# A change to a kernel

A Trainium2 kernel in raw Bass. Each change is traced through the code before it is run; then its result is given, and at the end why.

## The inputs

From the reference program:

~~~python
kernel_name = 'mk_vit_tower_postln_d1_tok_img1024_r4_62faad'
~~~

The reference program's inputs, by name, type and shape:

~~~text
x: float32 [64, 3, 96, 96]
L0_tok_g1: float32 [768]
L0_tok_b1: float32 [768]
L0_tok_W_mlp: float32 [768, 256]
L0_tok_b_mlp: float32 [256]
L0_tok_g2: float32 [256]
L0_tok_b2: float32 [256]
L0_attn_ln0_w: float32 [256]
L0_attn_ln0_b: float32 [256]
L0_attn_ln1_w: float32 [4, 256]
L0_attn_ln1_b: float32 [4, 256]
L0_attn_ln2_w: float32 [4, 256]
L0_attn_ln2_b: float32 [4, 256]
L0_attn_time_decay: float32 [4, 256]
L0_attn_time_first: float32 [4, 256]
L0_attn_tmk: float32 [4, 256]
L0_attn_tmv: float32 [4, 256]
L0_attn_tmr: float32 [4, 256]
L0_attn_Wk: float32 [4, 256, 256]
L0_attn_Wv: float32 [4, 256, 256]
L0_attn_Wr: float32 [4, 256, 256]
L0_attn_Wo: float32 [4, 256, 256]
L0_attn_cmk: float32 [4, 256]
L0_attn_cmr: float32 [4, 256]
L0_attn_Wck: float32 [4, 1024, 256]
L0_attn_Wcv: float32 [4, 256, 1024]
L0_attn_Wcr: float32 [4, 256, 256]
L0_ffn_ln1_g: float32 [256]
L0_ffn_ln1_b: float32 [256]
L0_ffn_Wqkv: float32 [256, 768]
L0_ffn_Wproj: float32 [256, 256]
L0_ffn_ln2_g: float32 [256]
L0_ffn_ln2_b: float32 [256]
L0_ffn_Wgate: float32 [256, 8]
L0_ffn_W1: float32 [8, 256, 1024]
L0_ffn_b1: float32 [8, 1024]
L0_ffn_W2: float32 [8, 1024, 256]
L0_ffn_b2: float32 [8, 256]
~~~

## The kernel

This version passes the check below. Parts that the changes do not touch are left out, as marked.

~~~python
from contextlib import ExitStack
import concourse.bass as bass
from concourse import mybir
P = 128
D = 256
NB = D // P
IMAGES, T = 64, 36
N = IMAGES * T
CHUNKS = 4
CI = IMAGES // CHUNKS
CT = CI * T
HALF = CT // 2
TILES = [(0, 128), (128, 128), (256, 128), (384, 128), (512, 64)]
NT = len(TILES)
GROUPS = [(0, 1), (2, 3), (4,)]
LAYERS = 4
FF = 1024
FB = FF // P
PATCH = 768
KP = PATCH // P
# ... lines 21 to 25 left out
F16 = mybir.dt.float16
# ... lines 27 to 29 left out
class Made:
    def __init__(self, sem, per, steps=CHUNKS, ahead=1):
        self.sem, self.per, self.steps, self.ahead = sem, per, steps, ahead
    def at(self, step, j=None):
        layer, c = step
        j = self.per if j is None else j
        if isinstance(layer, int):
            return self.per * (self.steps * layer + c + self.ahead) + j
        return layer * (self.steps * self.per) + (self.per * (c + self.ahead) + j)
def later(step, k):
    return step[0], step[1] + k
def bass_vit_tower(nc, t, out):
    with ExitStack() as ctx:
        def sb(name, shape, dt=F32):
            return ctx.enter_context(nc.sbuf_tensor(name, shape, dt))
        X = sb("X", [P, CHUNKS * NT, D])
# ... lines 46 to 57 stand in the diff
    EPS_TOK, EPS_0 = -1e-05, 1e-05
    with ExitStack() as ctx:
        def sb(name, shape, dt=F32):
            return ctx.enter_context(nc.sbuf_tensor("tok_" + name, shape, dt))
        used = []
        def sem(name):
            used.append(ctx.enter_context(nc.semaphore("tok_" + name)))
            return used[-1]
# ... lines 66 to 87 left out
        carrier = sem("carrier")
# ... lines 89 to 117 left out
        with nc.Block() as block:
# ... lines 119 to 237 left out
            def _(pe):
# ... lines 239 to 249 left out
                with nc.tensor.Fori(0, CHUNKS // pair) as n:
                    for c in range(pair):
                        pe.wait_ge(p_in[c], n * 48 + 48)
                        for i, (first, r) in enumerate(TILES):
                            pe.wait_ge(y_made, n * (pair * NT) + (c * NT + 1))
                            for k in range(KP):
                                a = nc.tensor.matmul(psY[0:r, i, 0:D], pT[c][:, k, first:first + r], W[:, k, :],
                                                     start=(k == 0), stop=(k == KP - 1))
                            a.then_inc(y_ready, 1)
# ... lines 259 to 264 stand in the diff
        def psum(name, shape):
            return ctx.enter_context(nc.psum_tensor("rw_" + name, shape, F32))
        def sem(name):
            return ctx.enter_context(nc.semaphore("rw_" + name))
        def made(name, per, ahead=1):
            return Made(sem(name), per, ahead=ahead)
        NPK = 11
        LN1W, LN1B, TMK, TMV, TMR, DECAY, FIRST, LN2W, LN2B, CMK, CMR = range(NPK)
        pk = sb("pk", [P, LAYERS, NPK, NB])
        pkv_a = sb("pkv_a", [P, 1, 5, NB])
        pkv_b = sb("pkv_b", [P, 1, 2, NB])
        pks_1 = sb("pks_1", [P, 1, 2, NB])
# ... lines 277 to 283 stand in the diff
        bs2 = sb("bs2", [P, NT, 6])
# ... lines 285 to 291 left out
        h1 = sb("h1", [P, NB, CT])
# ... lines 293 to 299 stand in the diff
        reset = sb("reset", [P, CP])
        wd = sb("wd", [P, NB, CP])
        PP = sb("PP", [P, NB, CP])
        E = sb("E", [P, 3, NB, CP])
# ... lines 304 to 307 left out
        relu = sb("relu", [P, 2, CT])
        kf = sb("kf", [P, FB, CT])
        tr = sb("tr", [P, NT, D])
        kv = sb("kv", [P, NT, D])
        ps_mat = psum("ps_mat", [P, 4, 512])
        ps_t = psum("ps_t", [P, 2, 512])
        ps_tok = psum("ps_tok", [P, 2, 512])
        pk_in = sem("pk_in")
        carrier = sem("carrier")
        pk_made = sem("pk_made")
# ... lines 318 to 324 stand in the diff
        pkb_copied = sem("pkb_copied")
        pk1_copied = sem("pk1_copied")
        pk2_copied = sem("pk2_copied")
        t1_ready = made("t1_ready", len(GROUPS))
# ... lines 329 to 331 left out
        ck_ready = made("ck_ready", FB)
        cr_ready = made("cr_ready", NT)
        cv_ready = made("cv_ready", NT)
        t1_out = made("t1_out", 2 * len(GROUPS))
        t2_out = made("t2_out", 2 * len(GROUPS))
        a_out = made("a_out", 6)
# ... lines 338 to 343 stand in the diff
        st1 = made("st1", 1)
# ... lines 345 to 352 left out
        mixb = made("mixb", 4)
# ... lines 354 to 364 left out
        yr_made = made("yr_made", 1)
        ys_made = made("ys_made", 1)
        sigmoid = made("sigmoid", len(GROUPS))
        gated = made("gated", len(GROUPS))
        res2 = made("res2", len(GROUPS), 2)
        ve1 = made("ve1", 1)
        ve2 = made("ve2", 1)
        rs1_made = made("rs1_made", 1)
        rs2_made = made("rs2_made", 1)
        def credit(eng, *sems):
            for s in sems:
                eng.sem_inc(s.sem, s.ahead * s.per)
# ... lines 377 to 386 left out
        with nc.Block() as block:
            @block.sync
            def _(sp):
                nc.sync.dma_start(pk[:], t["rwkv_vec"]).then_inc(pk_in, 16)
                def load(dst, name, layer, sem_in):
                    src = t[name][layer:layer + 1] if isinstance(layer, int) else t[name][bass.ds(layer, 1)]
                    nc.sync.dma_start(dst, src.rearrange("l p n -> p (l n)")).then_inc(sem_in, 16)
                def flat(w):
# ... lines 395 to 417 stand in the diff
                nc.gpsimd.memset(resets(K[:]), NEVER).then_inc(zeroed, 1)
# ... lines 419 to 422 left out
                nc.gpsimd.memset(mv1[:], 1.0).then_inc(zeroed, 1)
                nc.gpsimd.memset(mv2[:], 1.0).then_inc(zeroed, 1)
                pool.wait_ge(zeroed, 7)
                nc.gpsimd.memset(reset[:].rearrange("p (n t) -> p n t", t=TP)[:, :, 0:1], 2 * NEVER).then_inc(zeroed, 1)
                credit(pool, ve1, ve2, rs1_made, rs2_made, sigmoid, gated, res2)
                def root(mv, vr_, rs_, stats, ve, done, step):
                    pool.wait_ge(stats.sem, stats.at(step))
                    pool.sem_inc(carrier, 1)
                    nc.gpsimd.tensor_scalar(vr_, mv[:, :, 1], 1.0, EPS, ALU.mult, ALU.add).then_inc(ve.sem, 1)
                    pool.wait_ge(ve.sem, ve.at(step))
                    nc.gpsimd.tensor_tensor(rs_, vr_, half_neg[:, 0:NT], ALU.pow).then_inc(done.sem, 1)
# ... lines 434 to 443 stand in the diff
                        of = slice(tiles[0], tiles[-1] + 1)
                        pool.wait_ge(cr_out.sem, cr_out.at(s, tiles[-1] + 1))
                        pool.sem_inc(carrier, 1)
                        nc.gpsimd.tensor_scalar(tr[0:r, of, :], tr[0:r, of, :], 0.5, 0.5, ALU.mult, ALU.add
                                                ).then_inc(sigmoid.sem, 1)
                    for q, tiles in enumerate(GROUPS):
                        r = TILES[tiles[0]][1]
                        of = slice(tiles[0], tiles[-1] + 1)
                        x = X[0:r, NT * s[1] + tiles[0]:NT * s[1] + tiles[-1] + 1, :]
                        pool.wait_ge(sigmoid.sem, sigmoid.at(s, q + 1))
                        pool.wait_ge(cv_out.sem, cv_out.at(s, tiles[-1] + 1))
                        nc.gpsimd.tensor_tensor(kv[0:r, of, :], tr[0:r, of, :], kv[0:r, of, :], ALU.mult).then_inc(gated.sem, 1)
                        pool.wait_ge(gated.sem, gated.at(s, q + 1))
# ... lines 457 to 465 left out
            def _(pe):
# ... lines 467 to 483 left out
                def t1(s, first=False):
                    def free(q):
                        if first:
                            if s[1] == 1 or q == 2:
                                wait(t1_out, (0, s[1] - 1) if q < 2 else s, 6 if q < 2 else 2)
                        elif q < 2:
                            wait(t2_out, later(s, -2), 2 * q + 4)
                        else:
                            wait(t1_out, s, 2)
                    transposes(xn1, xn1_made, t1_ready, lambda q: (q + 1) % 2, free, s)
# ... lines 494 to 502 left out
                def channel_major(dst_pair, w, x):
                    for h in range(2):
                        for b in range(NB):
                            a = nc.tensor.matmul(ps_mat[:, 2 * dst_pair + h, 0:HALF], w(b),
                                                 x(b)[:, h * HALF:(h + 1) * HALF], start=(b == 0), stop=(b == NB - 1))
                    return a
                def keys(s, js, after_ck):
                    for j in js:
                        stream, m = divmod(j, 2)
# ... lines 512 to 518 left out
                def bank_of(s, kind, i):
                    return (3 * NT * s[1] + kind * NT + i) % 2
                def free_tok(s, kind, i):
                    users = (res1, cr_out, cv_out)
                    n = kind * NT + i - 2
                    if n < 0:
                        wait(cv_out, later(s, -1), n + NT + 1)
                    else:
                        wait(users[n // NT], s, n % NT + 1)
                def output(s):
                    wait(ys_made, s)
                    for i, (first, r) in enumerate(TILES):
                        free_tok(s, 0, i)
                        for b in range(NB):
                            a = nc.tensor.matmul(ps_tok[0:r, bank_of(s, 0, i), 0:D], ys[:, b, first:first + r], Wo[:, b, :],
# ... lines 534 to 540 stand in the diff
                        elif has(s, 1):
# ... lines 542 to 555 stand in the diff
                    wait(ck_sq, s)
                    for i, (first, r) in enumerate(TILES):
                        free_tok(s, 2, i)
                        for m in range(FB):
                            a = nc.tensor.matmul(ps_tok[0:r, bank_of(s, 2, i), 0:D], kf[:, m, first:first + r],
                                                 Wcv[:, m, :], start=(m == 0), stop=(m == FB - 1))
                        a.then_inc(cv_ready.sem, 1)
                def weights(sem_in, s):
                    if s[1] % CHUNKS == 0:
                        layer = s[0] + s[1] // CHUNKS
                        pe.wait_ge(sem_in, layer * 16 + 16)
                def step(s):
                    weights(wo_in, s)
                    output(s)
                    if has(s, 1):
                        weights(wa_in, later(s, 1))
                        keys(later(s, 1), range(4), later(s, -1))
                    t2(s)
                    if has(s, 1):
# ... lines 575 to 581 stand in the diff
                    weights(wcv_in, s)
                    channel_values(s)
                t1((0, 0), True)
# ... lines 585 to 589 left out
                        step((l, c))
                for c in range(CHUNKS):
# ... lines 592 to 605 stand in the diff
                        first = TILES[tiles[0]][0]
                        wait(ready, s, q + 1)
                        for b in range(NB):
# ... lines 609 to 620 stand in the diff
                    wait(mixb, later(s, -1))
                    evict(t2_ready, h2, pks_2, pk2_copied, t2_out, lambda q: q % 2, s, s[0])
                def images(ap):
                    return ap.rearrange("p h (n t) -> p h n t", t=T)
                def keys(s, js):
                    wait(ys_made, later(s, -1))
                    for j in js:
                        stream, m = divmod(j, 2)
                        wait(a_ready, s, j + 1)
                        src = images(ps_mat[:, 2 * (j % 2):2 * (j % 2) + 2, 0:HALF])
                        dst = tok((K, V, R)[stream], m).rearrange("p (h n) t -> p h n t", h=2)
# ... lines 632 to 635 left out
                        a.then_inc(a_out.sem, 1)
                def exponentials(s, b):
                    for e in range(3):
# ... lines 639 to 643 left out
                            a = nc.scalar.activation(x, x, ACT.Tanh, scale=-0.5)
                        a.then_inc(e_out.sem, 1)
                def channel_keys(s, ms):
                    for m in ms:
                        wait(ck_ready, s, m + 1)
                        wait(ck_sq, (s[0], s[1]), m - 1) if m >= 2 else wait(ck_sq, later(s, -1), FB - 1 + m)
                        dst = relu[:, m % 2, :].rearrange("p (h n) -> p h n", h=2)
                        nc.scalar.activation(dst, ps_mat[:, 2 * (m % 2):2 * (m % 2) + 2, 0:HALF], ACT.Relu
                                             ).then_inc(ck_relu.sem, 1)
                        wait(ck_relu, s, m + 1)
                        if m == 0:
                            wait(cv_ready, later(s, -1))
                        nc.scalar.activation(kf[:, m, :], relu[:, m % 2, :], ACT.Square).then_inc(ck_sq.sem, 1)
                def channel_gate(s):
                    wait(res2, later(s, -1))
                    for i, (_, r) in enumerate(TILES):
                        wait(cr_ready, s, i + 1)
                        nc.scalar.activation(tr[0:r, i, :], ps_tok[0:r, (3 * NT * s[1] + NT + i) % 2, 0:D], ACT.Tanh,
                                             scale=0.5).then_inc(cr_out.sem, 1)
                def channel_values(s):
                    for i, (_, r) in enumerate(TILES):
# ... lines 665 to 678 stand in the diff
                    channel_keys(s, (2, 3))
                    if has(s, 1):
# ... lines 681 to 693 left out
                for c in range(CHUNKS):
                    step((LAYERS - 1, c))
            @block.vector
# ... lines 697 to 703 stand in the diff
                nc.vector.tensor_scalar(pk[:, :, DECAY, :], pk[:, :, DECAY, :], -1.0, None, ALU.mult).then_inc(pk_made, 1)
                nc.vector.tensor_scalar(pk[:, :, TMK:TMR + 1, :], pk[:, :, TMK:TMR + 1, :], -1.0, None, ALU.add
# ... lines 706 to 728 left out
                def statistics1(s):
                    def ready(i):
# ... lines 731 to 750 left out
                def mix(h, pack, k, dst, b, done):
                    nc.vector.scalar_tensor_tensor(out=dst, in0=dh[:, b, :], scalar=pack[:, 0, k, b:b + 1], in1=h[:, b, :],
                                                   op0=ALU.mult, op1=ALU.add).then_inc(done.sem, 1)
                def one(buf, layer, a, z):
                    return buf[:, layer:layer + 1, a:z, :] if isinstance(layer, int) else buf[:, bass.ds(layer, 1), a:z, :]
                def mix_a(s):
                    if s[1] % CHUNKS == 0:
                        layer = s[0] + s[1] // CHUNKS
# ... lines 759 to 761 left out
                        dve.wait_ge(pka_copied, layer * 3 + 1)
# ... lines 763 to 765 left out
                    if not (isinstance(s[0], int) and CHUNKS * s[0] + s[1] < 2):
                        wait(mixb, later(s, -2))
                    differences(s, h1, t1_out, dh1)
                    wait(a_ready, later(s, -1))
                    for stream in range(3):
                        for b in range(NB):
                            mix(h1, pkv_a, stream, xa[:, stream, b, :], b, mixa)
                def mix_b(s):
                    if s[1] == 0:
# ... lines 775 to 784 stand in the diff
                    dve.wait_ge(pka_copied, layer * 3 + 3)
                    for b in range(NB):
                        wait(a_out, s, b + 1)
                        nc.vector.tensor_tensor_scan(PP[:, b, :], wd[:, b, :], K[:, b, :], 0.0, ALU.add, ALU.max
                                                     ).then_inc(pp_made.sem, 1)
                    for b in range(NB):
                        wait(pp_made, s, b + 1)
                        nc.vector.scalar_tensor_tensor(out=tok(E[:, 0], b), in0=before(PP, b), scalar=w(b), in1=tok(PP, b),
                                                       op0=ALU.add, op1=ALU.subtract).then_inc(ex_made.sem, 1)
                        nc.vector.tensor_tensor(tok(E[:, 1], b), tok(K, b), tok(PP, b), ALU.subtract).then_inc(ex_made.sem, 1)
                        nc.vector.scalar_tensor_tensor(out=tok(E[:, 2], b), in0=tok(K, b), scalar=u(b), in1=before(PP, b),
                                                       op0=ALU.add, op1=ALU.subtract).then_inc(ex_made.sem, 1)
# ... lines 797 to 850 left out
def attention(nc, t, X, H0, gate, src_i, exp_in, ident, half_neg):
    EPS = 1e-05
    HEADS, HD = 16, 16
    HB = HEADS // NB
    REP = 3
    HG = [(b, h, min(REP, HB - h)) for b in range(NB) for h in range(0, HB, REP)]
    NG = len(HG)
    RK = REP * T
    VC = HD + 1
    PAIRS = CI // 2
    SECOND = 64
    BOTH = SECOND + T
# ... lines 863 to 866 left out
    with ExitStack() as ctx:
        def sb(name, shape, dt=F32):
            return ctx.enter_context(nc.sbuf_tensor("at_" + name, shape, dt))
        def psum(name, shape, dt=F32):
            return ctx.enter_context(nc.psum_tensor("at_" + name, shape, dt))
        def made(name, per):
            return Made(ctx.enter_context(nc.semaphore("at_" + name)), per, 1)
        def sem(name):
            return ctx.enter_context(nc.semaphore("at_" + name))
# ... lines 876 to 880 left out
        row = sb("row", [P, 2, D])
# ... lines 882 to 895 left out
        h1 = sb("h1", [P, NB, CT])
        h2 = sb("h2", [P, NB, CT])
# ... lines 898 to 909 left out
        H2 = sb("H2", [P, NT, D])
# ... lines 911 to 914 left out
        spare = sb("spare", [P, 2, NT])
# ... lines 916 to 928 left out
        upto_tile = sb("upto_tile", [P, E, NT])
        counts = sb("counts", [P, E])
        before_tile = sb("before_tile", [P, E, NT])
        before = sb("before", [P, E, NT], BF16)
# ... lines 933 to 936 left out
        dst = sb("dst", [P, 2, NT])
        src = sb("src", [P, 2, NT])
# ... lines 939 to 947 left out
        ps_mT = ps_st[:, 448:512].bitcast(BF16)
        ps_oT = ps_x[:, 128:128 + 2 * BOTH]
        ps_pos = ps_a[:, 0, 0:E * NT]
        w_in = sem("w_in")
        h2_made = sem("h2_made")
        h2_scaled = made("h2_scaled", NT)
        const = sem("const")
        carrier = sem("carrier")
        zero = sem("zero")
# ... lines 957 to 973 left out
        t1_ready = made("t1_ready", len(GROUPS))
# ... lines 975 to 984 left out
        t1_out = made("t1_out", 2 * len(GROUPS))
# ... lines 986 to 988 left out
        e_out = made("e_out", PAIRS)
        oT_out = made("oT_out", PAIRS)
        t2_out = made("t2_out", 2 * len(GROUPS))
        lg_out = made("lg_out", 2)
        MASKED, PLACED, ROUTE = 16, 18, 28
        routed = made("routed", ROUTE)
        logits_exp = made("logits_exp", 1)
        counted = made("counted", 1)
        counts_made = sem("counts_made")
        gate_made = sem("gate_made")
        scattered = sem("scattered")
        def credit(eng, *sems):
            for s in sems:
                eng.sem_inc(s.sem, s.per)
# ... lines 1003 to 1015 left out
        with nc.Block() as block:
# ... lines 1017 to 1198 left out
                def t1(s, free_banks):
                    transposes(xn1, xn1_made, t1_ready, lambda q: free_banks() if q < 2 else wait(t1_out, s, 2), s)
# ... lines 1201 to 1265 left out
                def evict(ready, h, k, out_, s):
                    for q, tiles in enumerate(GROUPS):
                        width = sum(TILES[i][1] for i in tiles)
                        first = TILES[tiles[0]][0]
                        wait(ready, s, q + 1)
                        for b in range(NB):
                            nc.scalar.activation(h[:, b, first:first + width], ps_a[:, q % 2, b * width:(b + 1) * width],
                                                 ACT.Identity, bias=vec[:, k + 1, b:b + 1], scale=vec[:, k, b:b + 1]
                                                 ).then_inc(out_.sem, 1)
# ... lines 1275 to 1342 left out
            def _(dve):
# ... lines 1344 to 1416 left out
                def route(s, part):
# ... lines 1418 to 1431 left out
                    if part == 1:
# ... lines 1433 to 1450 left out
                        then(V.tensor_copy(maskb[:], mask[:]),
                             V.tensor_tensor_scan(flat(upto_tile[:]), flat(carry[:]), flat(mask[:]), 0.0, ALU.mult, ALU.add))
                        then(V.tensor_tensor(before_tile[:], upto_tile[:], mask[:], ALU.subtract))
                        by_n = counts[:].rearrange("p (e a) -> p e a", a=1)
                        then(V.tensor_tensor(before[:], before_tile[:], by_n.to_broadcast([P, E, NT]), ALU.add))
                        assert done[0] == MASKED, done[0]
                        V.tensor_tensor(by_n, by_n, upto_tile[:, :, NT - 1:NT], ALU.add).then_inc(counts_made, 1)
                    if part == 2:
                        wait(counted, s)
                        then(*(V.tensor_tensor(place[:, k], ps_pos.rearrange("p (e n) -> p e n", e=E), chosen[:, k], ALU.mult)
                               for k in range(2)))
                        assert done[0] == PLACED
                        then(*(V.tensor_reduce(pos[:, k, :], place[:, k].rearrange("p e n -> p n e"), AX.X, ALU.add)
                               for k in range(2)))
                        then(V.tensor_scalar(keep[:], pos[:], float(CAPACITY), None, ALU.is_le),
                             V.scalar_tensor_tensor(out=slot[:], in0=who[:].rearrange("p n k -> p k n"), scalar=float(CAPACITY),
                                                    in1=pos[:], op0=ALU.mult, op1=ALU.add))
                        then(V.tensor_scalar(slot[:], slot[:], -1.0, None, ALU.add))
                        here = slice(s[0] * NT, s[0] * NT + NT) if isinstance(s[0], int) else bass.ds(s[0] * NT + s[1] * NT, NT)
                        V.tensor_tensor(gate[:, :, here], best[:, :, 0:2].rearrange("p n k -> p k n"), keep[:], ALU.mult
                                        ).then_inc(gate_made, 1)
                        then(V.tensor_tensor(dst[:], slot[:], spare[:], ALU.subtract),
                             V.tensor_tensor(src[:], slot[:], keep[:], ALU.mult))
                        then(V.tensor_tensor(dst[:], dst[:], keep[:], ALU.mult))
                        then(V.tensor_tensor(dst[:], dst[:], spare[:], ALU.add))
                        dve.sem_inc(carrier, 1)
                        V.tensor_copy(src_i[:, :, here], src[:]).then_inc(gate_made, 1)
                        then(V.tensor_copy(dst_i[:], dst[:]))
                        V.tensor_scalar(spare[:], spare[:], float(NT * P), None, ALU.add).then_inc(counts_made, 1)
                        assert done[0] == ROUTE, done[0]
                def front(s):
                    for k in range(3):
                        front_norms(s, k)
# ... lines 1484 to 1499 left out
                def body(prev, s, nxt):
# ... lines 1501 to 1529 left out
                    for i, (_, r) in enumerate(TILES):
                        nc.vector.tensor_tensor(H2[0:r, i, :], xn2[0:r, i, :], row[0:r, 0, :], ALU.mult
                                                ).then_inc(h2_scaled.sem, 1)
                    for i, (_, r) in enumerate(TILES):
                        wait(h2_scaled, s, i + 1)
                        nc.vector.tensor_tensor(H2[0:r, i, :], H2[0:r, i, :], row[0:r, 1, :], ALU.add).then_inc(h2_made, 1)
                chunks(nc.vector, front, first_pair, body)
                for part in range(3):
                    route((CHUNKS - 1, 0), part)
def ffn_arrays(a, blocks):
    import numpy as np
# ... lines 1541 to 1575 left out
def experts(nc, t, X, H0, gate, src_i, exp_in, exp_out, out, half_neg):
    EPS = 1e-05
    TT = CHUNKS * NT
    with ExitStack() as ctx:
        def sb(name, shape, dt=F32):
            return ctx.enter_context(nc.sbuf_tensor("ex_" + name, shape, dt))
        def sem(name):
            return ctx.enter_context(nc.semaphore("ex_" + name))
# ... lines 1584 to 1660 left out
def expert_products(nc, t, exp_in, exp_out):
    E = 8
    TURN = 2
    with ExitStack() as ctx:
        def sb(name, shape, dt=F32):
            return ctx.enter_context(nc.sbuf_tensor("ep_" + name, shape, dt))
        def psum(name, shape, dt=F32):
            return ctx.enter_context(nc.psum_tensor("ep_" + name, shape, dt))
        def made(name, per):
            return Made(ctx.enter_context(nc.semaphore("ep_" + name)), per, TURN, TURN)
# ... lines 1671 to 1675 left out
        xr = sb("xr", [P, TURN, NT, D])
# ... lines 1677 to 1686 left out
        carrier = ctx.enter_context(nc.semaphore("ep_carrier"))
# ... lines 1688 to 1697 left out
        h_high = made("h_high", FB)
        h_out = made("h_out", FB)
        PASSES = ((0, 0), (0, 1), (1, 0))
        y_out = made("y_out", NT)
        y_stored = [ctx.enter_context(nc.semaphore(f"ep_y_stored{c}")) for c in range(TURN)]
        def credit(eng, *sems):
            for s in sems:
                eng.sem_inc(s.sem, s.ahead * s.per)
        with nc.Block() as block:
# ... lines 1707 to 1709 left out
                def load(c, e):
                    one = (lambda v: v[e:e + 1]) if isinstance(e, int) else (lambda v: v[bass.ds(e, 1)])
                    rows = one(exp_in[0:E * CT, :].rearrange("(e r) d -> e r d", e=E))
                    nc.sync.dma_start(xr[:, c, 0:4, :], rows[:, 0:4 * P, :].rearrange("e (i p) d -> p (e i) d", p=P)
                                      ).then_inc(x_in[c], 16)
                    nc.sync.dma_start(xr[0:64, c, 4, :], rows[:, 4 * P:CT, :].rearrange("e r d -> (e r) d")).then_inc(x_in[c], 16)
                    for dst, name, into in ((W1[:, c].rearrange("p k f -> p (k f)"), "W1", w1_in), (b1[:, c, :], "b1", w1_in),
                                            (W2[:, c].rearrange("p k f -> p (k f)"), "W2", w2_in), (b2[:, c, :], "b2", w2_in)):
                        nc.sync.dma_start(dst, one(t[name]).rearrange("e p n -> p (e n)")).then_inc(into[c], 16)
# ... lines 1719 to 1752 left out
            def _(pe):
# ... lines 1754 to 1756 left out
                def transposes(s, qs):
                    c = s[1] % TURN
                    pe.wait_ge(x_in[c], loads(s))
                    for q in qs:
# ... lines 1761 to 1765 left out
                        for i in tiles:
                            r = TILES[i][1]
                            at = TILES[i][0] - TILES[tiles[0]][0]
# ... lines 1769 to 1772 left out
                def step(s, nxt):
# ... lines 1774 to 1776 left out
                    for m in range(FB):
                        wait(h_high, s, m - 1) if m >= 2 else wait(h_high, later(s, -1))
                        for h in range(2):
                            for k, (w, x) in enumerate(PASSES):
                                for b in range(NB):
                                    a = nc.tensor.matmul(ps_h[:, 2 * (m % 2) + h, 0:HALF], W1s[:, c, w, b, m * P:(m + 1) * P],
                                                         xT[:, c, x, b, h * HALF:(h + 1) * HALF],
                                                         start=(k == b == 0), stop=(k == 2 and b == NB - 1))
                        a.then_inc(h_ready.sem, 1)
# ... lines 1786 to 1797 stand in the diff
                        a.then_inc(y_ready.sem, 1)
# ... lines 1799 to 1801 left out
            def _(act):
                wait = lambda m, s, j=None: act.wait_ge(m.sem, m.at(s, j))
                credit(act, t_high, w1_high, w2_high, h_gelu, h_high)
                def high_parts(s):
                    c = s[1] % TURN
                    wait(h_ready, later(s, -TURN))
                    for q, tiles in enumerate(GROUPS):
                        width = sum(TILES[i][1] for i in tiles)
                        first = TILES[tiles[0]][0]
# ... lines 1811 to 1940 left out
~~~

## The check

Each version is built for the chip and then run in the instruction-level simulator with its race detector on. The run must end, and the outputs must be finite and agree with the reference within bounds. A version can fail by a data race, a semaphore race, a deadlock, NaN or inf, wrong values, a read of memory that it has not written, or a refusal by the build. The simulator fills memory that was never written with NaN and refuses most reads of bytes that still belong to an earlier tile.

## Change 1, to the kernel above

~~~diff
--- before.py
+++ after.py
@@ -46,12 +46,12 @@
         H0 = sb("H0", [P, CHUNKS * NT, D])
         ident = sb("ident", [P, P])
         half_neg = sb("half_neg", [P, 8])
-        gate = sb("gate", [P, 2, CHUNKS * NT])
-        src_i = sb("src_i", [P, 2, CHUNKS * NT], mybir.dt.uint32)
         exp_in = nc.dram_tensor("exp_in", (2 * N + 2 * CHUNKS * NT * P, D), F32, kind="Internal").ap()
         exp_out = nc.dram_tensor("exp_out", (2 * N, D), F32, kind="Internal").ap()
         used = tokenizer(nc, t, X, H0, ident, half_neg)
         rwkv(nc, t, X, ident, half_neg, used)
+        gate = sb("gate", [P, 2, CHUNKS * NT])
+        src_i = sb("src_i", [P, 2, CHUNKS * NT], mybir.dt.uint32)
         attention(nc, t, X, H0, gate, src_i, exp_in, ident, half_neg)
         experts(nc, t, X, H0, gate, src_i, exp_in, exp_out, out, half_neg)
 def tokenizer(nc, t, X, H0, ident, half_neg):
@@ -259,6 +259,9 @@
     return used
 def rwkv(nc, t, X, ident, half_neg, used):
     EPS = 1e-05
+    PIECES = 4
+    PIECE = NB * FF // PIECES
+    PASSES = ((0, 0), (0, 1), (1, 0))
     with ExitStack() as ctx:
         def sb(name, shape, dt=F32):
             return ctx.enter_context(nc.sbuf_tensor("rw_" + name, shape, dt))
@@ -277,7 +280,8 @@
         pks_2 = sb("pks_2", [P, 1, 2, NB])
         Wa = sb("Wa", [P, 3, NB, D])
         Wo = sb("Wo", [P, NB, D])
-        Wck = sb("Wck", [P, NB, FF])
+        Wck = sb("Wck", [P, 2, PIECE])
+        Wcks = sb("Wcks", [P, 2, NB * FF], F16)
         Wcr = sb("Wcr", [P, NB, D])
         Wcv = sb("Wcv", [P, FB, D])
         bs1 = sb("bs1", [P, NT, 6])
@@ -293,7 +297,8 @@
         h2 = sb("h2", [P, NB, CT])
         dh = sb("dh", [P, NB, CT])
         xa = sb("xa", [P, 3, NB, CT])
-        xb = sb("xb", [P, 2, NB, CT])
+        xk = sb("xk", [P, 2, NB, CT], F16)
+        xr = sb("xr", [P, NB, CT])
         K = sb("K", [P, NB, CP])
         V = sb("V", [P, NB, CP])
         R = sb("R", [P, NB, CP])
@@ -318,7 +323,9 @@
         zeroed = sem("zeroed")
         wa_in = sem("wa_in")
         wo_in = sem("wo_in")
-        wck_in = sem("wck_in")
+        wck_in = [sem(f"wck_in{half}") for half in range(2)]
+        wck_high = sem("wck_high")
+        wck_low = sem("wck_low")
         wcr_in = sem("wcr_in")
         wcv_in = sem("wcv_in")
         pka_copied = sem("pka_copied")
@@ -338,6 +345,8 @@
         e_out = made("e_out", 6)
         ck_relu = made("ck_relu", FB)
         ck_sq = made("ck_sq", FB)
+        xk_high = made("xk_high", NB)
+        xk_low = made("xk_low", NB)
         cr_out = made("cr_out", NT)
         cv_out = made("cv_out", NT)
         res1 = made("res1", NT)
@@ -395,23 +404,36 @@
                     return w.rearrange("p a n -> p (a n)")
                 load(Wa.rearrange("p s b n -> p (s b n)"), "Wkvr", 0, wa_in)
                 load(flat(Wo), "Wo", 0, wo_in)
-                load(flat(Wck), "Wck", 0, wck_in)
+                def load_piece(layer, q):
+                    half = q % 2
+                    if not isinstance(layer, int) or PIECES * layer + q >= 2:
+                        sp.wait_ge(wck_low, layer * PIECES + (q - 1))
+                        sp.sem_inc(carrier, 1)
+                    src = t["Wck"][layer:layer + 1] if isinstance(layer, int) else t["Wck"][bass.ds(layer, 1)]
+                    nc.sync.dma_start(Wck[:, half], src[:, :, q * PIECE:(q + 1) * PIECE].rearrange("l p n -> p (l n)")
+                                      ).then_inc(wck_in[half], 16)
+                for q in range(2):
+                    load_piece(0, q)
                 load(flat(Wcr), "Wcr", 0, wcr_in)
                 load(flat(Wcv), "Wcv", 0, wcv_in)
                 for x in used:
                     sp.sem_clear(x)
                 with nc.sync.Fori(0, LAYERS - 1) as l:
+                    for q in range(2, PIECES):
+                        load_piece(l, q)
+                    for q in range(2):
+                        load_piece(l + 1, q)
                     sp.wait_ge(a_ready.sem, a_ready.at((l, 3)))
                     sp.sem_inc(carrier, 1)
                     load(Wa.rearrange("p s b n -> p (s b n)"), "Wkvr", l + 1, wa_in)
                     sp.wait_ge(wo_ready.sem, wo_ready.at((l, 3)))
                     load(flat(Wo), "Wo", l + 1, wo_in)
-                    sp.wait_ge(ck_ready.sem, ck_ready.at((l, 3)))
-                    load(flat(Wck), "Wck", l + 1, wck_in)
                     sp.wait_ge(cr_ready.sem, cr_ready.at((l, 3)))
                     load(flat(Wcr), "Wcr", l + 1, wcr_in)
                     sp.wait_ge(cv_ready.sem, cv_ready.at((l, 3)))
                     load(flat(Wcv), "Wcv", l + 1, wcv_in)
+                for q in range(2, PIECES):
+                    load_piece(LAYERS - 1, q)
             @block.gpsimd
             def _(pool):
                 resets = lambda buf: buf.rearrange("p b (n t) -> p (b n) t", t=TP)[:, :, 0:1]
@@ -434,10 +456,19 @@
                 norm1 = lambda s: root(mv1, vr[:, 0, :], rs1[:], mv1_made, ve1, rs1_made, s)
                 norm2 = lambda s: root(mv2, vr[:, 1, :], rs2[:], mv2_made, ve2, rs2_made, s)
                 def step(s):
+                    low_pieces(s, range(2))
                     norm2(s)
                     if has(s, 2):
                         norm1(later(s, 2))
+                    low_pieces(s, range(2, PIECES))
                     residual2(s)
+                def low_pieces(s, qs):
+                    if s[1] == 0:
+                        for q in qs:
+                            pool.wait_ge(wck_high, s[0] * PIECES + (q + 1))
+                            of = slice(q * PIECE, (q + 1) * PIECE)
+                            nc.gpsimd.tensor_tensor(Wcks[:, 1, of], Wck[:, q % 2], Wcks[:, 0, of], ALU.subtract
+                                                    ).then_inc(wck_low, 1)
                 def residual2(s):
                     for q, tiles in enumerate(GROUPS):
                         r = TILES[tiles[0]][1]
@@ -534,7 +565,7 @@
                                                  start=(b == 0), stop=(b == NB - 1))
                         a.then_inc(wo_ready.sem, 1)
                 def channel_keys(s):
-                    wait(mixb, s, 2)
+                    wait(xk_high, s)
                     for m in range(FB):
                         if m >= 2:
                             wait(ck_relu, s, m - 1)
@@ -542,14 +573,22 @@
                             wait(a_out, later(s, 1), 5 + m)
                         else:
                             wait(ck_relu, later(s, -1), FB - 1 + m)
-                        channel_major(m % 2, lambda b: Wck[:, b, m * P:(m + 1) * P], lambda b: xb[:, 0, b, :]
-                                      ).then_inc(ck_ready.sem, 1)
+                        for h in range(2):
+                            for k, (w, x) in enumerate(PASSES):
+                                if m == h == 0 and k == 2:
+                                    wait(xk_low, s)
+                                for b in range(NB):
+                                    a = nc.tensor.matmul(ps_mat[:, 2 * (m % 2) + h, 0:HALF],
+                                                         Wcks[:, w, b * FF + m * P:b * FF + (m + 1) * P],
+                                                         xk[:, x, b, h * HALF:(h + 1) * HALF],
+                                                         start=(k == b == 0), stop=(k == 2 and b == NB - 1))
+                        a.then_inc(ck_ready.sem, 1)
                 def channel_gate(s):
                     wait(mixb, s, 4)
                     for i, (first, r) in enumerate(TILES):
                         free_tok(s, 1, i)
                         for b in range(NB):
-                            a = nc.tensor.matmul(ps_tok[0:r, bank_of(s, 1, i), 0:D], xb[:, 1, b, first:first + r],
+                            a = nc.tensor.matmul(ps_tok[0:r, bank_of(s, 1, i), 0:D], xr[:, b, first:first + r],
                                                  Wcr[:, b, :], start=(b == 0), stop=(b == NB - 1))
                         a.then_inc(cr_ready.sem, 1)
                 def channel_values(s):
@@ -575,7 +614,8 @@
                         keys(later(s, 1), (4, 5), None)
                     if has(s, 2):
                         t1(later(s, 2))
-                    weights(wck_in, s)
+                    if s[1] == 0:
+                        pe.wait_ge(wck_low, s[0] * PIECES + PIECES)
                     channel_keys(s)
                     weights(wcr_in, s)
                     channel_gate(s)
@@ -592,14 +632,14 @@
                     step((LAYERS - 1, c))
             @block.scalar
             def _(act):
-                credit(act, t1_out, t2_out, a_out, e_out, ck_relu, ck_sq, cr_out, cv_out)
+                credit(act, t1_out, t2_out, a_out, e_out, ck_relu, ck_sq, xk_high, cr_out, cv_out)
                 wait = lambda m, s, j=None: act.wait_ge(m.sem, m.at(s, j))
                 act.wait_ge(pk_in, 16)
                 nc.scalar.activation(pk[:, :, DECAY, :], pk[:, :, DECAY, :], ACT.Exp).then_inc(pk_made, 1)
                 def copy_pack(dst, layer, k, done):
                     src = pk[:, layer:layer + 1, k:k + 2, :] if isinstance(layer, int) else pk[:, bass.ds(layer, 1), k:k + 2, :]
                     nc.scalar.activation(dst[:], src, ACT.Copy).then_inc(done, 1)
-                def evict(ready, h, par, par_copied, out_, bank, s, layer):
+                def evict(ready, h, par, par_copied, out_, bank, s, layer, between=lambda: None):
                     act.wait_ge(par_copied, layer + 1)
                     for q, tiles in enumerate(GROUPS):
                         width = sum(TILES[i][1] for i in tiles)
@@ -609,12 +649,15 @@
                             nc.scalar.activation(h[:, b, first:first + width], ps_t[:, bank(q), b * width:(b + 1) * width],
                                                  ACT.Identity, bias=par[:, 0, 1, b:b + 1], scale=par[:, 0, 0, b:b + 1]
                                                  ).then_inc(out_.sem, 1)
-                def t1(s):
+                        if q == 0:
+                            between()
+                def t1(s, between=lambda: None):
                     if s[1] % CHUNKS == 0:
                         layer = s[0] + s[1] // CHUNKS
                         copy_pack(pks_1, layer, LN1W, pk1_copied)
                     wait(mixa, later(s, -1))
-                    evict(t1_ready, h1, pks_1, pk1_copied, t1_out, lambda q: (q + 1) % 2, s, s[0] + s[1] // CHUNKS)
+                    evict(t1_ready, h1, pks_1, pk1_copied, t1_out, lambda q: (q + 1) % 2, s, s[0] + s[1] // CHUNKS,
+                          between)
                 def t2(s):
                     if s[1] == 0:
                         copy_pack(pks_2, s[0], LN2W, pk2_copied)
@@ -665,14 +708,30 @@
                         wait(cv_ready, s, i + 1)
                         nc.scalar.activation(kv[0:r, i, :], ps_tok[0:r, (3 * NT * s[1] + 2 * NT + i) % 2, 0:D], ACT.Copy
                                              ).then_inc(cv_out.sem, 1)
+                def high_keys_input(s):
+                    wait(ck_ready, later(s, -1))
+                    for b in range(NB):
+                        wait(mixb, s, b + 1)
+                        nc.scalar.activation(xk[:, 0, b, :], relu[:, b, :], ACT.Copy).then_inc(xk_high.sem, 1)
+                def high_pieces(s, qs):
+                    if s[1] == 0:
+                        wait(ck_ready, later(s, -1))
+                        for q in qs:
+                            act.wait_ge(wck_in[q % 2], (s[0] * (PIECES // 2) + (q // 2 + 1)) * 16)
+                            nc.scalar.activation(Wcks[:, 0, q * PIECE:(q + 1) * PIECE], Wck[:, q % 2], ACT.Copy
+                                                 ).then_inc(wck_high, 1)
                 def step(s):
+                    high_pieces(s, range(2))
                     if has(s, 1):
                         keys(later(s, 1), range(4))
+                    high_pieces(s, range(2, PIECES))
                     t2(s)
                     if has(s, 1):
                         keys(later(s, 1), (4, 5))
                     if has(s, 2):
-                        t1(later(s, 2))
+                        t1(later(s, 2), lambda: high_keys_input(s))
+                    else:
+                        high_keys_input(s)
                     channel_keys(s, (0, 1))
                     if has(s, 1):
                         exponentials(later(s, 1), 0)
@@ -697,7 +756,7 @@
             def _(dve):
                 credit(dve, res1, st1, st2, mv1_made, mv2_made, xn1_made, xn2_made, dh1, dh2, mixa, mixb, pp_made,
                        ex_made, ev_made, bb_made, aa_made, n1_made, n2_made, nu_made, c1_made, den_made, inv_made,
-                       yr_made, ys_made)
+                       yr_made, ys_made, xk_low)
                 wait = lambda m, s, j=None: dve.wait_ge(m.sem, m.at(s, j))
                 dve.wait_ge(pk_made, 1)
                 dve.wait_ge(zeroed, 8)
@@ -775,10 +834,15 @@
                         nc.vector.tensor_copy(pkv_b[:], one(pk, s[0], CMK, CMR + 1)).then_inc(pkb_copied, 1)
                         dve.wait_ge(pkb_copied, s[0] + 1)
                     differences(s, h2, t2_out, dh2)
+                    wait(ck_sq, later(s, -1))
                     wait(cr_ready, later(s, -1))
-                    for stream in range(2):
+                    for stream, dst in enumerate((relu, xr)):
                         for b in range(NB):
-                            mix(h2, pkv_b, stream, xb[:, stream, b, :], b, mixb)
+                            mix(h2, pkv_b, stream, dst[:, b, :], b, mixb)
+                    for b in range(NB):
+                        wait(xk_high, s, b + 1)
+                        nc.vector.tensor_tensor(xk[:, 1, b, :], relu[:, b, :], xk[:, 0, b, :], ALU.subtract
+                                                ).then_inc(xk_low.sem, 1)
                 def scan(s, between=lambda: None):
                     w, u = (lambda b: pkv_a[:, 0, 3, b:b + 1]), (lambda b: pkv_a[:, 0, 4, b:b + 1])
                     layer = s[0] + s[1] // CHUNKS
@@ -1786,12 +1850,14 @@
                     if nxt:
                         transposes(nxt, (0, 1))
                     wait(w2_out, s)
-                    wait(h_out, s)
+                    wait(h_high, s)
                     for i, (first, r) in enumerate(TILES):
                         if nxt and i == 1:
                             transposes(nxt, (2,))
                         wait(y_out, s, i - 1) if i >= 2 else wait(y_out, later(s, -1))
                         for k, (x, w) in enumerate(PASSES):
+                            if i == 0 and k == 2:
+                                wait(h_out, s)
                             for m in range(FB):
                                 a = nc.tensor.matmul(ps_y[0:r, i % 2, 0:D], hids[:, x, m, first:first + r], W2s[:, c, w, m, :],
                                                      start=(k == m == 0), stop=(k == 2 and m == FB - 1))
~~~

### Trace

1. The hunks in order.
 - `gate`, `src_i` are allocated after `rwkv`.
 - `PIECES`, `PIECE`, `PASSES` are added to `rwkv`.
 - `Wck` becomes [P,2,512] fp32, and `Wcks` [P,2,2048] F16 is new.
 - `xb` becomes `xk` (F16, two parts) and `xr`.
 - Semaphores `wck_in[0..1]`, `wck_high`, `wck_low`, `xk_high`, `xk_low` are added.
 - Sync: `load_piece` replaces the whole-`Wck` load and its `ck_ready` wait.
 - GpSimd: `low_pieces`.
 - PE: `channel_keys` in three passes over PSUM `ps_mat`; `channel_gate` reads `xr`; a `wck_low` wait replaces `weights(wck_in, s)`.
 - ScalarE: credit for `xk_high`, `between`, `high_keys_input`, `high_pieces`.
 - VectorE: credit for `xk_low`; `mix_b` writes `relu` and `xr`, then the low part of `xk`.
 - `expert_products`: the `h_out` wait moves to `i == 0 and k == 2`.

2. Space. Removed: `Wck` 8192 and `xb` 2·2·576·4 = 9216, so 17408. Added: 4096 + 8192 + 4608 + 4608 = 21504. The two moved buffers take 320 bytes out of the rwkv phase. Net growth is 3776 bytes per partition. Lines 285-291 and 304-307 hold further buffers that are not printed, so no total can be formed. The verdict does not rest on this.

3. Moved `gate` and `src_i`. Is either used before its allocation? `tokenizer` and `rwkv` do not receive them. In `attention`, `route` writes both at `here`. Closed.

4. Staging halves of `Wck`. Global piece g = 4·layer+q goes to half g%2 and waits `wck_low >= g-1`, which is the count once piece g-2 has its low part. Piece 2 waits for 1, piece 3 for 2, piece 4 (layer 1, q 0) for 3, and piece 15 for 14. The low part of g-2 itself waits `wck_high`, so the ScalarE read is over too. Each `wck_in[half]` has one DMA outstanding: layer 0 waits 16, 16, 32, 32 and layer 1 waits 48, 48, 64, 64. This obeys the Trainium skill's DMA page, which makes only the full multiple of 16 a sign of landed data. Closed.

5. Reuse of `Wcks`. In layer 1 `high_pieces` starts with `wait(ck_ready, later(s, -1))`, the last keys product of layer 0. GpSimd overwrites row 1 only after `wck_high`, so it inherits that order. PE waits `wck_low` for 4, 8, 12, 16 before its first product of a layer, and low implies high. All weight reads are covered.

6. Can the piece chain deadlock? ScalarE needs pieces 2 and 3 before `t2`. Their loads need low parts 0 and 1, which GpSimd makes before `norm2`. Low parts 2 and 3 come after `norm1(later(s, 2))`; PE already runs `t1(later(s, 2))`, dependent on that norm, before `channel_keys(s)`. Sync issues the pieces ahead of its waits on `(l, 3)`. No printed cycle appears.

7. Reuse of `relu` as fp32 key input. `mix_b(s)` waits `ck_sq` of the previous chunk, all 8, so old squares have finished reading. For chunk (0,0) that wait is 8·(−1+1)+8 = 8, met by the ScalarE credit. Could `channel_keys` on ScalarE overwrite `relu` while VectorE still subtracts? It first waits `ck_ready` at m = 0. That increment sits on the last matmul of m = 0, behind `wait(xk_low, s)`, whose value covers both b. Closed through PE.

8. High part of `xk`. ScalarE waits `ck_ready` of the previous chunk, then `mixb` at 1 and 2, and writes `xk[:, 0, b, :]`. PE begins with `wait(xk_high, s)`: for chunk (0,0), at = 2·(0+0+1)+2 = 4, which is credit 2 plus two copies. Reads of `xk[:, 0]` are ordered.

9. Low part of `xk`. VectorE waits `xk_high` at b+1 and writes `xk[:, 1, b, :]` with `.then_inc(xk_low.sem, 1)`. PE places its wait by `if m == h == 0 and k == 2: wait(xk_low, s)`. Which pass first reads x = 1? The constant is `PASSES = ((0, 0), (0, 1), (1, 0))` and the loop unpacks `for k, (w, x) in enumerate(PASSES)`. By hand at m = 0, h = 0:
 - k = 0: w = 0, x = 0, reads `Wcks[:, 0]`, `xk[:, 0]`.
 - k = 1: w = 0, x = 1, reads `Wcks[:, 0]`, `xk[:, 1]`, with no `xk_low` wait yet.
 - k = 2: w = 1, x = 0, now the wait stands, before a pass reading `xk[:, 0]`.
 The wait is one pass late for this unpacking.

10. Could another wait order the k = 1 read? `wait(xk_high, s)` only releases both parties: VectorE's subtraction for b = 1 starts on the same count 4 that lets PE start. The m = 0 wait on `a_out` or `ck_relu` concerns PSUM eviction by ScalarE. The wait on `wck_low` concerns weights and stands only at s[1] = 0. `mixb` at 4 comes later, in `channel_gate`, and precedes the low writes on VectorE anyway. Nothing orders VectorE's write of `xk[:, 1]` with PE's read of it in pass k = 1. In chunk (0,0) the bytes may even be unwritten; later they may hold the previous chunk's low part. A middle chunk such as (1,2) and the last (3,3) have the same gap. From h = 1 on, the reads are behind the wait.

11. The expert hunk for comparison. It unpacks `(x, w)`: k = 0 gives x 0, w 0; k = 1 gives x 0, w 1; k = 2 gives x 1, w 0. There the first use of `hids[:, 1]` is at k = 2, where `wait(h_out, s)` stands, and `h_high` covers the high part. That placement fits its own tuple order.

12. Remaining: `xr` is written after `cr_ready` of the previous chunk and read after `mixb` 4, ordered. VectorE now waits `xk_high`, which ScalarE raises after the first `t1` eviction. The order of `mix_b` against the norm of (s+2) is in left-out lines, so no cycle is claimed.

13. Weighing. The unordered pair is VectorE's write of `xk[:, 1, b, :]` and PE's read of it at m = 0, h = 0, k = 1. It is present in every chunk on every schedule, so the race detector should meet it first in chunk (0,0). A report of unwritten bytes is possible there only if PE is early enough. A refusal for space cannot be shown. The forecast is a data race.

Verdict before the run: it fails with a data race (chance of passing: 4 in 100).

### Result

The version read memory that it had not written, or went out of bounds.

~~~text
RuntimeError: Attempt to read data for sbuf tensor rw_xk (id: 53) accessed memory that's potentially conflicting with
  - tok_pR1 (line 61, 
~~~

## Trying a fix

Steps 9 and 10 found it: `rw_xk` is the tensor read too early, and `tok_pR1`, where the message is cut, an earlier owner of its bytes. The low part must come last; unpacking `(x, w)`, as in step 11, keeps the wait at k = 2.

~~~diff
--- before.py
+++ after.py
@@ -575,5 +575,5 @@
                             wait(ck_relu, later(s, -1), FB - 1 + m)
                         for h in range(2):
-                            for k, (w, x) in enumerate(PASSES):
+                            for k, (x, w) in enumerate(PASSES):
                                 if m == h == 0 and k == 2:
                                     wait(xk_low, s)
~~~

Passes k = 0 and 1 now read `xk[:, 0]`, covered by `xk_high`; the first read of `xk[:, 1]` is k = 2, behind `xk_low`. Reading `Wcks[:, 1]` one pass earlier is safe, since the `wck_low` wait precedes the layer's products. The three products summed are unchanged. A second fault could hide in the left-out VectorE order, where `mix_b` now waits for ScalarE inside `t1`, but the printed counts close, so a pass is likelier. Chance of passing: 80 in 100.

The patched version stopped with an error in the simulator.

~~~text
RuntimeError: Attempt to update semaphore #191 ex_ones_in but uncleared and last updated by rw_rs2_made
~~~

### A second try, on top of the first

The first fault is gone, and another that it hid now shows. Semaphore #191, which `ex_ones_in` updates, was last updated as `rw_rs2_made` and never cleared. Change 1 raises the phase's semaphores by five: `wck_in` becomes two, and `wck_high`, `wck_low`, `xk_high`, `xk_low` are new. The earlier version passed, so likely freed numbers return only after the others are spent, and these five push `experts` into them. Only the tokenizer's are cleared, by `for x in used`. A repair must clear the `rw_` semaphores after that phase and before `experts`. The end of the `dve` stream in `attention` lies between; collecting them in `sem` also covers `made`.

~~~diff
--- before.py
+++ after.py
@@ -50,8 +50,9 @@
         exp_out = nc.dram_tensor("exp_out", (2 * N, D), F32, kind="Internal").ap()
         used = tokenizer(nc, t, X, H0, ident, half_neg)
-        rwkv(nc, t, X, ident, half_neg, used)
+        spent = []
+        rwkv(nc, t, X, ident, half_neg, used, spent)
         gate = sb("gate", [P, 2, CHUNKS * NT])
         src_i = sb("src_i", [P, 2, CHUNKS * NT], mybir.dt.uint32)
-        attention(nc, t, X, H0, gate, src_i, exp_in, ident, half_neg)
+        attention(nc, t, X, H0, gate, src_i, exp_in, ident, half_neg, spent)
         experts(nc, t, X, H0, gate, src_i, exp_in, exp_out, out, half_neg)
 def tokenizer(nc, t, X, H0, ident, half_neg):
@@ -258,5 +259,5 @@
                             a.then_inc(y_ready, 1)
     return used
-def rwkv(nc, t, X, ident, half_neg, used):
+def rwkv(nc, t, X, ident, half_neg, used, spent):
     EPS = 1e-05
     PIECES = 4
@@ -269,5 +270,6 @@
             return ctx.enter_context(nc.psum_tensor("rw_" + name, shape, F32))
         def sem(name):
-            return ctx.enter_context(nc.semaphore("rw_" + name))
+            spent.append(ctx.enter_context(nc.semaphore("rw_" + name)))
+            return spent[-1]
         def made(name, per, ahead=1):
             return Made(sem(name), per, ahead=ahead)
@@ -913,5 +915,5 @@
                 for c in range(CHUNKS):
                     step((LAYERS - 1, c))
-def attention(nc, t, X, H0, gate, src_i, exp_in, ident, half_neg):
+def attention(nc, t, X, H0, gate, src_i, exp_in, ident, half_neg, spent):
     EPS = 1e-05
     HEADS, HD = 16, 16
@@ -1601,4 +1603,6 @@
                 for part in range(3):
                     route((CHUNKS - 1, 0), part)
+                for x in spent:
+                    dve.sem_clear(x)
 def ffn_arrays(a, blocks):
     import numpy as np
~~~

Every `rw_` semaphore is zeroed after its phase and before `experts` can update its number, in the pattern already used for the tokenizer's. The run reached an `ex_` update with no complaint about an `at_` one, so clearing during `attention` should touch nothing live. The risks are a clear issued from VectorE, where the printed one is issued from sync, and wrong values in `experts`, not yet compared. A pass is likelier. Chance of passing: 77 in 100.

The patched version passed the check.

The passing run confirms both repairs together, in the simulator and not on a chip: the patch cures, and gives up no ordering or overlap of the change. The clears had no run alone. How numbers are reused is inferred, and "Only the tokenizer's are cleared" holds for printed lines. "must clear" is too strong: using fewer numbers could also serve. "The low part must come last" is false: `(w, x)` with the wait at k = 1 would be ordered too.

## Why change 1 failed

A wait covers only reads placed behind it. Before the change `wait(mixb, s, 2)` stood ahead of every `xb[:, 0]` read, so one wait covered the whole product. The simulator refuses most reads of bytes that still belong to an earlier tile, as these did. A chip would be harmed too (not run): the Trainium skill's architecture page says engines run in parallel and synchronize only through semaphores, so PE could multiply stale data.

The second rule is one that the simulator checks: a semaphore number passed on to a later phase with a count left over has to be cleared before its new owner updates it. On a chip a count left over could let the new owner's waits pass early (not run). With fewer semaphores in `rwkv`, the kernel before the change passed without this clear.

The trace in hindsight. Steps 9 and 10 found the exact read and the missing order; step 13 chose the wrong report. It said "the race detector should meet it first in chunk (0,0)" and held unwritten bytes possible "only if PE is early enough", without estimating who is earlier. The printed code allows it: one PE pass over x = 0 is two matmuls of `HALF` = 288 columns, about 240 ns each cold, so the b = 1 read of pass 1 comes roughly 720 ns after the release if PE already stands at that wait. VectorE's subtraction for b = 1 cannot start before that release, and in `mix_b` the two `xr` mixes over `CT` = 576 elements, each about 757 ns by the Vector page's formula for an fp32 add, stand ahead of both subtractions. These are estimates, not run. `xk` is also a fresh buffer in chunk (0,0), with no earlier write of `xk[:, 1]`, so an early read there can only meet bytes that `xk` has not written.

The space figures in step 2 and the counts in steps 4, 7 and 8 recount correctly. The trace missed a second fault: step 1 lists the new semaphores and step 2 totals the bytes, but no step asks what the added semaphores do to the numbers that later phases receive.

To carry over. When a product is split into high and low passes with a wait placed by pass number, unpack the pass tuple by hand and find the first pass that reads the late operand. If the buffer is new and this is its first trip, expect a stale-memory report when the reader can reach the bytes ahead of the writer. Count added semaphores as well as bytes: a later phase may receive a number that nobody cleared.
